# A change to a kernel

A Trainium2 kernel in Tile for eight cores. Each change is traced through the code before it is run; then its result is given, and at the end why.

## The inputs

From the reference program:

~~~python
kernel_name = 'mk_prb_d1_jaxref_r4_607e33'
_drawn_inputs = setup_float32
def setup_float32(seed: int=0):
    np.random.seed(seed)
    _w = jnp.asarray
    def _L0_attn_setup():
        import jax, jax.numpy as jnp
        import numpy as np
        EMBED_DIM = 256
        NUM_HEADS = 16
        HEAD_DIM = EMBED_DIM // NUM_HEADS
        SCALING = HEAD_DIM ** (-0.5)
        key = jax.random.key(0)
        k1, k2, k3, k4, k5 = jax.random.split(key, 5)
        B, S, E, H = (2, 512, EMBED_DIM, NUM_HEADS)
        x = jax.random.normal(k1, (B, S, E), dtype=jnp.float32)
        W_A = jax.random.normal(k2, (H, E), dtype=jnp.float32) * E ** (-0.5)
        W_V = jax.random.normal(k3, (E, E), dtype=jnp.float32) * E ** (-0.5)
        W_O = jax.random.normal(k4, (E, E), dtype=jnp.float32) * E ** (-0.5)
        b_O = jax.random.normal(k5, (E,), dtype=jnp.float32) * 0.01
        return {'x': x, 'W_A': W_A, 'W_V': W_V, 'W_O': W_O, 'b_O': b_O}
    _L0_attn_in = _L0_attn_setup()
    def _L0_ffn_setup():
        import jax, jax.numpy as jnp
        import numpy as np
        B, S, D, E, K = (4, 512, 256, 8, 2)
        H = 4 * D
        key = jax.random.key(0)
        k0, k1, k2, k3 = jax.random.split(key, 4)
        x = jax.random.normal(k0, (B, S, D), dtype=jnp.float32)
        router_w = jax.random.normal(k1, (E, D), dtype=jnp.float32) * 0.02
        w1 = jax.random.normal(k2, (E, H, D), dtype=jnp.float32) * 0.02
        w2 = jax.random.normal(k3, (E, D, H), dtype=jnp.float32) * 0.02
        return {'x': x, 'router_w': router_w, 'w1': w1, 'w2': w2}
    _L0_ffn_in = _L0_ffn_setup()
    _d = {'L0_attn_x': _L0_attn_in['x'], 'L0_attn_W_A': _L0_attn_in['W_A'], 'L0_attn_W_V': _L0_attn_in['W_V'], 'L0_attn_W_O': _L0_attn_in['W_O'], 'L0_attn_b_O': _L0_attn_in['b_O'], 'L0_ffn_router_w': _L0_ffn_in['router_w'], 'L0_ffn_w1': _L0_ffn_in['w1'], 'L0_ffn_w2': _L0_ffn_in['w2']}
    _x0 = _d['L0_attn_x']
    _d['L0_attn_x'] = jax.random.normal(jax.random.fold_in(jax.random.key(0), 1), (4, 1024, 256), dtype=_x0.dtype)
    del _x0
    return _d
def setup_float32(seed=0):
    import zlib
    import numpy as np
    out = dict(_drawn_inputs(seed))
    spreads = {}
    factors = {'L0_attn_W_A': 2.862, 'L0_attn_b_O': 5.825}
    for name, (base, spread) in spreads.items():
        noise = np.random.default_rng([zlib.crc32(name.encode()), seed]).standard_normal(out[name].shape)
        drawn = base * np.exp(spread * noise) if base else spread * noise
        out[name] = jnp.asarray(drawn.astype(out[name].dtype))
    for name, factor in factors.items():
        out[name] = (out[name] * factor).astype(out[name].dtype)
    return out
def setup_inputs():
    return {k: jnp.asarray(v).astype(jnp.bfloat16) for k, v in setup_float32(0).items()}
~~~

## The kernel

This version passes the check below. Lines that stand in the diff are not repeated here, as marked.

~~~python
# ... lines 1 to 12 stand in the diff
def kernel(tc, ins, outs):
    nc = tc.nc
    x = ins["L0_attn_x"]
# ... lines 16 to 315 stand in the diff
~~~

## The check

Each version is built for the chip and then run in the instruction-level simulator with its race detector on. The run must end, and the outputs must be finite and agree with the reference within bounds. A version can fail by a data race, a semaphore race, a deadlock, NaN or inf, wrong values, a read of memory that it has not written, or a refusal by the build. The simulator fills memory that was never written with NaN and refuses most reads of bytes that still belong to an earlier tile. Tile gives a tile its slot at its first write; tiles of one tag take their slots in the order in which the code first writes them, while other ready work may be reordered; a deadlock over slots is found when the kernel is built. The race detector takes semaphore waits and drains, with what follows from them, as order. Queue order serves between TensorE's matmuls and transposes, except in the row-tile case below; on another engine it does not order a compute instruction's write after an earlier compute instruction's read, whatever the distance. It also counts as data races, when nothing orders them, two engines on one PSUM bank and 32-partition quadrant, reads included; two matmuls from different row tiles of one tiling mode into one bank and quadrant; and two Pool instructions in which different Q7 cores both read or both write the same 16 partitions, the cores being counted from each operand's start partition. A wait on an engine's compute instruction covers its earlier compute instructions. Most reads of SBUF or PSUM bytes last written under another tensor's name are refused, padding included.

## Change 1, to the kernel above

~~~diff
--- before.py
+++ after.py
@@ -1,12 +1,15 @@
 import concourse.bass as bass
 import concourse.tile as tile
 from concourse import mybir
+from concourse.libnrt import PhysicalAddress, get_dma_mask_from_physical, logical_to_physical_core_id
 BF = mybir.dt.bfloat16
 F32 = mybir.dt.float32
+U32 = mybir.dt.uint32
 I32 = mybir.dt.int32
 ALU = mybir.AluOpType
 ACT = mybir.ActivationFunctionType
 AX = mybir.AxisListType
+ET = mybir.EngineType
 GROUPS = [list(range(8))]
 def input_shard_spec():
     return {"L0_attn_x": (("core_a", "core_b"), None, None)}
@@ -16,300 +19,379 @@
     WA, WV, WO, bO = ins["L0_attn_W_A"], ins["L0_attn_W_V"], ins["L0_attn_W_O"], ins["L0_attn_b_O"]
     RW, W1, W2 = ins["L0_ffn_router_w"], ins["L0_ffn_w1"], ins["L0_ffn_w2"]
     out = outs[0]
-    NG = 3
-    C = 64 * NG
-    NJ = 4 * NG
+    NG = 4
+    PE, DVE, AC, PL, SP = ET.PE, ET.DVE, ET.Activation, ET.Pool, ET.SP
     with (
         tc.tile_pool(name="const", bufs=1) as cp,
         tc.tile_pool(name="work", bufs=1) as wp,
         tc.tile_pool(name="small", bufs=1) as sp,
         tc.tile_pool(name="dram", bufs=1, space=bass.MemoryType.DRAM) as dp,
         tc.tile_pool(name="ptp", bufs=2, space=bass.MemoryType.PSUM) as ptp,
-        tc.tile_pool(name="pmm", bufs=6, space=bass.MemoryType.PSUM) as pmm,
+        tc.tile_pool(name="pmm", bufs=4, space=bass.MemoryType.PSUM) as pmm,
+        tc.tile_pool(name="pac", bufs=2, space=bass.MemoryType.PSUM) as pac,
+        tc.manual_schedule(engines={PE, DVE, AC, PL}),
     ):
-        pid = nc.partition_id()
-        par = pid % 2
         xb = wp.tile([128, 8, 256], BF, name="xb")
-        xo = wp.tile([128, 4, 256], BF, name="xo")
-        xv = x[0].rearrange("(q r p) f -> p q r f", r=2, p=128)
-        nc.sync.dma_start(out=xo[:], in_=xv[:, :, bass.ds(par, 1), :].rearrange("p q r f -> p (q r) f"))
+        xv = x[0].rearrange("(b p) f -> p b f", p=128)
         ra = wp.tile([24, 256], BF, name="ra")
         nc.scalar.dma_start(out=ra[0:8, :], in_=RW[:, :])
+        nc.sync.dma_start(out=xb[:, 0:4, :], in_=xv[:, 0:4, :])
         nc.scalar.dma_start(out=ra[8:24, :], in_=WA[:, :])
-        nc.sync.dma_start(out=xb[:], in_=x[0].rearrange("(b p) f -> p b f", p=128))
-        wv_s = wp.tile([128, 2, 256], BF, name="wv_s")
-        nc.scalar.dma_start(out=wv_s[:], in_=WV[:, :].rearrange("(t p) e -> p t e", p=128))
+        nc.scalar.dma_start(out=xb[:, 4:8, :], in_=xv[:, 4:8, :])
+        par_t = nc.tensor.partition_id() % 2
+        par_v = nc.vector.partition_id() % 2
+        par_p = nc.gpsimd.partition_id() % 2
+        pid = nc.sync.partition_id()
+        par_s = pid % 2
         w1_s = wp.tile([128, 8, 256], BF, name="w1_s")
         nc.sync.dma_start(out=w1_s[:], in_=W1[bass.ds(pid, 1)].rearrange("o (t p) d -> p (o t) d", p=128))
+        wv_s = wp.tile([128, 256], BF, name="wv_s")
+        nc.sync.dma_start(out=wv_s[:], in_=WV[bass.ds(par_s * 128, 128), :])
         w2_s = wp.tile([128, 2, 1024], BF, name="w2_s")
         nc.sync.dma_start(out=w2_s[:], in_=W2[bass.ds(pid, 1)].rearrange("o (t p) h -> p (o t) h", p=128))
         wo_s = wp.tile([128, 2, 256], BF, name="wo_s")
-        nc.scalar.dma_start(out=wo_s[:], in_=WO[:, :].rearrange("(t p) e -> p t e", p=128))
-        bo_s = wp.tile([1, 256], BF, name="bo_s")
-        nc.scalar.dma_start(out=bo_s[:], in_=bO[:].rearrange("(o f) -> o f", o=1))
-        ident = cp.tile([128, 128], BF, name="ident")
-        nc.gpsimd.memset(ident[:], 1.0)
-        nc.gpsimd.affine_select(out=ident[:], in_=ident[:], compare_op=ALU.is_equal, fill=0.0, base=0, pattern=[[-1, 128]], channel_multiplier=1)
-        flip = cp.tile([128, 128], BF, name="flip")
-        nc.gpsimd.memset(flip[:], 1.0)
-        nc.gpsimd.affine_select(out=flip[:], in_=flip[:], compare_op=ALU.is_equal, fill=0.0, base=-127, pattern=[[1, 128]], channel_multiplier=1)
-        upper = cp.tile([128, 128], BF, name="upper")
-        nc.gpsimd.memset(upper[:], 1.0)
-        nc.gpsimd.affine_select(out=upper[:], in_=upper[:], compare_op=ALU.is_gt, fill=0.0, base=0, pattern=[[1, 128]], channel_multiplier=-1)
+        nc.sync.dma_start(out=wo_s[:], in_=WO[:, :].rearrange("(t p) e -> p t e", p=128))
+        bo_s = wp.tile([1, 2, 256], BF, name="bo_s")
+        for t in range(2):
+            nc.sync.dma_start(out=bo_s[:, t, :], in_=bO[:].rearrange("(o f) -> o f", o=1))
+        def diag(dt, name, op, base, step, mult):
+            t = cp.tile([128, 128], dt, name=name)
+            nc.gpsimd.memset(t[:], 1.0)
+            nc.gpsimd.affine_select(out=t[:], in_=t[:], compare_op=op, fill=0.0, base=base, pattern=[[step, 128]], channel_multiplier=mult)
+            return t
+        ident = diag(BF, "ident", ALU.is_equal, 0, -1, 1)
         ones = cp.tile([128, 128], BF, name="ones")
         nc.vector.memset(ones[:], 1.0)
-        iot = cp.tile([128, C], BF, name="iot")
-        nc.gpsimd.iota(iot[:], pattern=[[1, C]], base=1, channel_multiplier=0, allow_small_or_imprecise_dtypes=True)
-        w8 = cp.tile([128, 8], F32, name="w8")
-        nc.gpsimd.iota(w8[:], pattern=[[-1, 8]], base=8, channel_multiplier=0, allow_small_or_imprecise_dtypes=True)
-        pi = cp.tile([128, 1], I32, name="pi")
-        nc.gpsimd.iota(pi[:], pattern=[[0, 1]], base=0, channel_multiplier=1)
-        nc.vector.tensor_single_scalar(pi[:], pi[:], 15, op=ALU.bitwise_and)
-        pf = cp.tile([128, 1], F32, name="pf")
-        nc.vector.tensor_copy(pf[:], pi[:])
-        slot = cp.tile([128, NJ], F32, name="slot")
-        nc.gpsimd.iota(slot[:], pattern=[[16, NJ]], base=1, channel_multiplier=0, allow_small_or_imprecise_dtypes=True)
-        nc.vector.tensor_scalar(slot[:], slot[:], pf[:, 0:1], None, op0=ALU.add)
         epst = cp.tile([128, 1], F32, name="epst")
         nc.vector.memset(epst[:], 1e-5)
-        def layernorm(src, dst, nb, nm):
-            st = sp.tile([128, nb, 6], F32, name=f"st_{nm}")
-            mv = sp.tile([128, nb, 2], F32, name=f"mv_{nm}")
-            rs = sp.tile([128, nb], F32, name=f"rs_{nm}")
-            for b in range(nb):
-                nc.vector.bn_stats(st[:, b, :], src[:, b, :])
-                nc.vector.bn_aggr(mv[:, b, :], st[:, b, :])
-            nc.scalar.activation(rs[:], mv[:, :, 1], ACT.Sqrt, bias=epst[:, 0:1])
-            nc.vector.reciprocal(rs[:], rs[:])
-            for b in range(nb):
-                nc.vector.tensor_scalar(dst[:, b, :], src[:, b, :], mv[:, b, 0:1], rs[:, b : b + 1], op0=ALU.subtract, op1=ALU.mult)
-        xno = wp.tile([128, 4, 256], BF, name="xno")
-        layernorm(xo, xno, 4, "o")
+        e8 = cp.tile([128, 8], F32, name="e8")
+        nc.gpsimd.iota(e8[:], pattern=[[1, 8]], base=0, channel_multiplier=0, allow_small_or_imprecise_dtypes=True)
+        upper = diag(BF, "upper", ALU.is_gt, 0, 1, -1)
+        iot = cp.tile([128, 96, 8], BF, name="iot")
+        nc.gpsimd.iota(iot[:], pattern=[[1, 96], [0, 8]], base=1, channel_multiplier=0, allow_small_or_imprecise_dtypes=True)
+        rst = sp.tile([24, 6], F32, name="rst")
+        rmv = sp.tile([24, 2], F32, name="rmv")
+        rhl = wp.tile([24, 2, 256], BF, name="rhl")
+        nc.vector.bn_stats(rst[:], ra[:])
+        nc.vector.bn_aggr(rmv[:], rst[:])
+        nc.vector.tensor_scalar(rhl[:, 0, :], ra[:], rmv[:, 0:1], None, op0=ALU.subtract)
+        nc.vector.scalar_tensor_tensor(rhl[:, 1, :], ra[:], rmv[:, 0:1], rhl[:, 0, :], op0=ALU.subtract, op1=ALU.subtract)
         tpr = ptp.tile([128, 1024], BF, name="tp")
-        for t in range(2):
-            nc.tensor.transpose(tpr[:, t * 24 : t * 24 + 24], ra[:, t * 128 : t * 128 + 128], ident[0:24, 0:24])
-        raT = wp.tile([128, 2, 24], BF, name="raT")
-        nc.vector.tensor_copy(raT[:], tpr[:, 0:48].rearrange("p (t n) -> p t n", t=2))
-        tpo = ptp.tile([128, 1024], BF, name="tp")
-        for q in range(4):
+        for dh in range(2):
+            for u in range(2):
+                k = dh * 2 + u
+                nc.tensor.transpose(tpr[:, k * 24 : k * 24 + 24], rhl[:, u, dh * 128 : dh * 128 + 128], ident[0:24, 0:24])
+        raT = wp.tile([128, 2, 48], BF, name="raT")
+        nc.scalar.copy(raT[:], tpr[:, 0:96].rearrange("p (t n) -> p t n", t=2))
+        row_t = (par_t * 4, 4 - par_t * 4)
+        row_v = (par_v * 4, 4 - par_v * 4)
+        st = sp.tile([128, 8, 6], F32, name="st")
+        mv = sp.tile([128, 8, 2], F32, name="mv")
+        rs = sp.tile([128, 8], F32, name="rs")
+        def stats(hf, q):
+            b = hf * 4 + q
+            nc.vector.bn_stats(st[:, b, :], xb[:, bass.ds(row_v[hf] + q, 1), :])
+            nc.vector.bn_aggr(mv[:, b, :], st[:, b, :])
+        def rstd(hf):
+            sl = slice(hf * 4, hf * 4 + 4)
+            nc.scalar.activation(rs[:, sl], mv[:, sl, 1], ACT.Sqrt, bias=epst[:, 0:1])
+            nc.vector.reciprocal(rs[:, sl], rs[:, sl])
+        xT = wp.tile([128, 2, 2, 512], BF, name="xT")
+        def x_transposes(hf):
+            tp = ptp.tile([128, 1024], BF, name="tp")
             for dh in range(2):
-                nc.tensor.transpose(tpo[:, (dh * 4 + q) * 128 : (dh * 4 + q + 1) * 128], xno[:, q, dh * 128 : dh * 128 + 128], ident[:])
-        xoT = wp.tile([128, 2, 512], BF, name="xoT")
-        nc.vector.tensor_copy(xoT[:].rearrange("p t n -> p (t n)"), tpo[:])
-        lgp = pmm.tile([128, 512], F32, name="mm")
-        lg = lgp[:, 0:32].rearrange("p (q e) -> p q e", e=8)
-        for q in range(4):
-            for dh in range(2):
-                nc.tensor.matmul(lg[:, q, :], lhsT=xoT[:, dh, q * 128 : q * 128 + 128], rhs=raT[:, dh, 0:8], start=(dh == 0), stop=(dh == 1))
+                for q in range(4):
+                    nc.tensor.transpose(tp[:, (dh * 4 + q) * 128 : (dh * 4 + q + 1) * 128], xb[:, bass.ds(row_t[hf] + q, 1), dh * 128 : dh * 128 + 128].rearrange("p o d -> p (o d)"), ident[:])
+            return tp
+        stats(0, 0)
+        stats(0, 1)
+        tpo = x_transposes(0)
+        nc.vector.tensor_copy(xT[:, 0, 0, :], tpo[:, 0:512])
+        nc.scalar.copy(xT[:, 0, 1, :], tpo[:, 512:1024])
+        tpx = x_transposes(1)
+        stats(0, 2)
+        stats(0, 3)
+        lgs = []
+        def logits(hf):
+            lg = pmm.tile([128, 512], F32, name="mm")
+            for q in range(4):
+                for dh in range(2):
+                    nc.tensor.matmul(lg[:, q * 48 : q * 48 + 48], lhsT=xT[:, hf, dh, q * 128 : q * 128 + 128], rhs=raT[:, dh, :], start=(dh == 0), stop=(dh == 1))
+            return lg[:, 0:192].rearrange("p (q n) -> p q n", q=4)
+        lgs.append(logits(0))
+        rstd_ = rstd
+        nc.scalar.activation(rs[:, 0:4], mv[:, 0:4, 1], ACT.Sqrt, bias=epst[:, 0:1])
+        for dh in range(2):
+            nc.scalar.copy(xT[:, 1, dh, :], tpx[:, dh * 512 : dh * 512 + 512])
         def s48(nm, dt=F32):
             return sp.tile([128, 4, 8], dt, name=nm)
-        def bc(ap):
-            return ap.unsqueeze(2).to_broadcast([128, 4, 8])
-        w8b = w8[:].unsqueeze(1).to_broadcast([128, 4, 8])
+        def bc(ap, shape=(128, 4, 8)):
+            return ap.unsqueeze(len(shape) - 1).to_broadcast(list(shape))
         l = s48("l")
-        nc.vector.tensor_copy(l[:], lg)
-        ohs = []
-        m1 = None
-        cur = l
-        for it in range(2):
-            m = sp.tile([128, 4], F32, name=f"m_{it}")
-            nc.vector.tensor_reduce(m[:], cur[:], axis=AX.X, op=ALU.max)
-            key = s48(f"key{it}")
-            nc.vector.tensor_tensor(key[:], cur[:], bc(m[:]), op=ALU.is_equal)
-            nc.vector.tensor_tensor(key[:], key[:], w8b, op=ALU.mult)
-            r = sp.tile([128, 4], F32, name=f"r_{it}")
-            nc.vector.tensor_reduce(r[:], key[:], axis=AX.X, op=ALU.max)
-            oh = s48(f"oh{it}")
-            nc.vector.tensor_tensor(oh[:], key[:], bc(r[:]), op=ALU.is_equal)
-            ohs.append(oh)
-            if it == 0:
-                m1 = m
-                l2 = s48("l2")
-                nc.vector.scalar_tensor_tensor(l2[:], oh[:], -3.0e38, l[:], op0=ALU.mult, op1=ALU.add)
-                cur = l2
+        lo8 = s48("lo8")
+        nc.vector.tensor_copy(lo8[:], lgs[0][:, :, 24:32])
+        nc.vector.tensor_tensor(l[:], lgs[0][:, :, 0:8], lo8[:], op=ALU.add)
+        mx = s48("mx")
+        ix = s48("ix", U32)
+        for q in range(4):
+            nc.vector.max(mx[:, q, :], l[:, q, :])
+        for q in range(4):
+            nc.vector.max_index(ix[:, q, :], mx[:, q, :], l[:, q, :])
+        ixf = sp.tile([128, 4, 2], F32, name="ixf")
+        nc.vector.tensor_copy(ixf[:], ix[:, :, 0:2])
+        oh = sp.tile([128, 4, 2, 8], F32, name="oh")
+        nc.vector.tensor_tensor(oh[:], e8[:].unsqueeze(1).unsqueeze(1).to_broadcast([128, 4, 2, 8]), ixf[:].unsqueeze(3).to_broadcast([128, 4, 2, 8]), op=ALU.is_equal)
         mask = s48("mask", BF)
-        nc.vector.tensor_tensor(mask[:], ohs[0][:], ohs[1][:], op=ALU.add)
+        nc.vector.tensor_tensor(mask[:], oh[:, :, 0, :], oh[:, :, 1, :], op=ALU.add)
+        nc.vector.reciprocal(rs[:, 0:4], rs[:, 0:4])
+        xn = wp.tile([128, 4, 256], BF, name="xn")
+        for q in range(4):
+            nc.gpsimd.tensor_scalar(xn[:, q : q + 1, :], xb[:, bass.ds(par_p * 4 + q, 1), :], mv[:, q, 0:1], rs[:, q : q + 1], op0=ALU.subtract, op1=ALU.mult)
         ppp = pmm.tile([128, 512], F32, name="mm")
-        pp = ppp[:, 0:32].rearrange("p (q e) -> p q e", e=8)
-        for b in range(3):
-            n = 3 - b
-            nc.tensor.matmul(pp[:, b + 1 : 4, :], lhsT=ones[:], rhs=mask[:, b : b + 1, :].to_broadcast([128, n, 8]), start=(b == 0), stop=False, skip_group_check=True)
-        nc.tensor.matmul(pp, lhsT=upper[:], rhs=mask[:], start=False, stop=True, skip_group_check=True)
-        posm = s48("posm")
-        nc.vector.scalar_tensor_tensor(posm[:], pp, 1.0, mask[:], op0=ALU.add, op1=ALU.mult)
-        P = wp.tile([128, 4, 8, C], BF, name="P")
-        for q in range(4):
-            for e in range(8):
-                nc.vector.tensor_scalar(P[:, q, e, :], iot[:], posm[:, q, e : e + 1], None, op0=ALU.is_equal)
-        xrs = []
-        for g in range(NG):
-            xs = wp.tile([128, 8, 2, 64], BF, name=f"xs{g}")
-            for dh in range(2):
-                ps = pmm.tile([128, 512], F32, name="mm")
-                for q in range(4):
-                    nc.tensor.matmul(ps[:], lhsT=xno[:, q, dh * 128 : dh * 128 + 128], rhs=P[:, q, :, g * 64 : g * 64 + 64], start=(q == 0), stop=(q == 3))
-                if dh == 0:
-                    nc.scalar.copy(xs[:, :, dh, :], ps[:].rearrange("p (e s) -> p e s", e=8))
-                else:
-                    nc.vector.tensor_copy(xs[:, :, dh, :], ps[:].rearrange("p (e s) -> p e s", e=8))
-            xr = wp.tile([128, 8, 2, 64], BF, name=f"xr{g}")
-            with tc.collective(replica_groups=GROUPS, shared_outs=[xr[:]], sems=1) as cc:
-                (rv,) = cc.sems
-                inc = cc.remote_dma_broadcast_einops(
-                    xr[:].rearrange("p r t s -> p r (t s)"), xs[:].rearrange("p r t s -> p r (t s)"), remote_sem=rv, rearrange="R P S F -> S P R F")
-                cc.wait_inc(rv, inc, acquire=[xr[:]])
-            xrs.append(xr)
-        gate = s48("gate")
-        nc.vector.tensor_tensor(gate[:], l[:], bc(m1[:]), op=ALU.subtract)
-        nc.scalar.activation(gate[:], gate[:], ACT.Exp)
-        ssum = sp.tile([128, 4], F32, name="ssum")
-        nc.vector.tensor_reduce(ssum[:], gate[:], axis=AX.X, op=ALU.add)
-        nc.vector.reciprocal(ssum[:], ssum[:])
-        nc.vector.tensor_tensor(gate[:], gate[:], mask[:], op=ALU.mult)
-        nc.vector.tensor_tensor(gate[:], gate[:], bc(ssum[:]), op=ALU.mult)
-        xnb = wp.tile([128, 8, 256], BF, name="xnb")
-        layernorm(xb, xnb, 8, "b")
-        xbT = wp.tile([128, 2, 1024], BF, name="xbT")
-        for dh in range(2):
-            tp = ptp.tile([128, 1024], BF, name="tp")
-            for b in range(8):
-                nc.tensor.transpose(tp[:, b * 128 : b * 128 + 128], xnb[:, b, dh * 128 : dh * 128 + 128], flip[:])
-            nc.vector.tensor_copy(xbT[:, dh, :], tp[:])
-        zps = []
-        for hf in range(2):
-            zp = pmm.tile([128, 512], F32, name="mm")
-            for dh in range(2):
-                nc.tensor.matmul(zp[0:16, :], lhsT=raT[:, dh, 8:24], rhs=xbT[:, dh, hf * 512 : hf * 512 + 512], start=(dh == 0), stop=(dh == 1))
-            zps.append(zp)
-        zm = sp.tile([16, 2], F32, name="zm")
-        for hf in range(2):
-            nc.vector.tensor_reduce(zm[:, hf : hf + 1], zps[hf][0:16, :], axis=AX.X, op=ALU.max)
-        zn = sp.tile([16, 1], F32, name="zn")
-        nc.vector.tensor_reduce(zn[:], zm[:], axis=AX.X, op=ALU.max)
-        nc.vector.tensor_scalar(zn[:], zn[:], -0.25, None, op0=ALU.mult)
-        ze = sp.tile([16, 1024], F32, name="ze")
-        zs = sp.tile([16, 2], F32, name="zs")
-        for hf in range(2):
-            nc.scalar.activation(ze[:, hf * 512 : hf * 512 + 512], zps[hf][0:16, :], ACT.Exp, bias=zn[:, 0:1], scale=0.25, accum_out=zs[:, hf : hf + 1])
-        zr = sp.tile([16, 1], F32, name="zr")
-        nc.vector.tensor_reduce(zr[:], zs[:], axis=AX.X, op=ALU.add)
-        nc.vector.reciprocal(zr[:], zr[:])
-        zsb = wp.tile([16, 1280], BF, name="zsb")
-        nc.vector.memset(zsb[:, 0:256], 0.0)
-        nc.vector.tensor_scalar(zsb[:, 256:1280].rearrange('h (b t) -> h b t', t=128), ze[:].rearrange('h (b t) -> h b t', t=128)[:, :, ::-1], zr[:, 0:1], None, op0=ALU.mult)
-        zb = dp.tile([16, 1408], BF, name="zb")
-        nc.sync.dma_start(out=zb[:, bass.ds((1 - par) * 128, 1280)], in_=zsb[:])
-        T = wp.tile([128, 16, 1024], BF, name="T")
-        zfull = zb[:]
-        for hq in range(4):
-            src = bass.AP(zfull.tensor, zfull.offset + hq * 4 * 1408 + 256 - 127, [[1, 128], [1408, 4], [1, 1024]])
-            nc.sync.dma_start(out=T[:, hq * 4 : hq * 4 + 4, :], in_=src)
-        wvT = wp.tile([128, 2, 256], BF, name="wvT")
-        woT = wp.tile([128, 2, 256], BF, name="woT")
-        for s_, d_ in ((wv_s, wvT), (wo_s, woT)):
-            tp = ptp.tile([128, 1024], BF, name="tp")
-            for t in range(2):
-                for u in range(2):
-                    nc.tensor.transpose(tp[:, u * 256 + t * 128 : u * 256 + t * 128 + 128], s_[:, t, u * 128 : u * 128 + 128], ident[:])
-            nc.vector.tensor_copy(d_[:].rearrange("p t n -> p (t n)"), tp[:, 0:512])
+        pp = ppp[:, 0:32].rearrange("p (h q e) -> p h q e", h=2, e=8)
+        maskv = mask[:].rearrange("p (h q) e -> p h q e", h=2)
+        nc.tensor.matmul(ppp[:, 0:32], lhsT=upper[:], rhs=mask[:], start=True, stop=False, skip_group_check=True)
+        nc.tensor.matmul(pp[:, :, 1, :], lhsT=ones[:], rhs=maskv[:, :, 0, :], start=False, stop=True, skip_group_check=True)
+        lgs.append(logits(1))
         w1T = wp.tile([128, 2, 1024], BF, name="w1T")
-        for dh in range(2):
+        def w1_trans(dh):
             tp = ptp.tile([128, 1024], BF, name="tp")
             for t in range(8):
                 nc.tensor.transpose(tp[:, t * 128 : t * 128 + 128], w1_s[:, t, dh * 128 : dh * 128 + 128], ident[:])
             nc.scalar.copy(w1T[:, dh, :], tp[:])
-        w2T = wp.tile([128, 8, 256], BF, name="w2T")
-        for k in range(2):
+        w1_trans(0)
+        posm = s48("posm", BF)
+        nc.vector.scalar_tensor_tensor(posm[:], ppp[:, 0:32].rearrange("p (q e) -> p q e", e=8), 1.0, mask[:], op0=ALU.add, op1=ALU.mult)
+        P = wp.tile([128, 4, 96, 8], BF, name="P")
+        def build_P(g):
+            hf, c = divmod(g, 2)
+            for q in (2 * hf, 2 * hf + 1):
+                nc.vector.tensor_tensor(P[:, q, c * 48 : c * 48 + 48, :], iot[:, c * 48 : c * 48 + 48, :], posm[:, q : q + 1, :].to_broadcast([128, 48, 8]), op=ALU.is_equal)
+        xs = [wp.tile([128, 8, 2, 48], BF, name=f"xs{g}") for g in range(NG)]
+        xr = [wp.tile([128, 8, 2, 48], BF, name=f"xr{g}") for g in range(NG)]
+        ys = [wp.tile([128, 3, 256], BF, name=f"y{g}") for g in range(NG)]
+        yr = [wp.tile([128, 3, 256], BF, name=f"yr{g}") for g in range(NG)]
+        attR = wp.tile([128, 512], BF, name="attR")
+        every = wp.tile([128, 2, 8, 512], BF, name="every")
+        nc.gpsimd.memset(every[:].rearrange("p a r f -> p (a r f)"), 0.0)
+        with tc.collective(replica_groups=GROUPS, shared_outs=[t[:] for t in (*xr, *yr, attR, every)], sems=11) as cc:
+            def p2p(sem, dst, src, target):
+                for arm in tc.SwitchCoreId([PL]):
+                    r = arm.logical % 8
+                    phys = logical_to_physical_core_id(arm.logical - r + target(r), arm.node_id_4)
+                    pa = PhysicalAddress.from_phys(phys, node_id=arm.node_id_4)
+                    cc.remote_dma(dst(r), src(r), remote_sem=sem, pid=pa.pnc, routing_id=pa.rid, dma_engine_mask=get_dma_mask_from_physical(arm.pa.phys, phys))
+            def dispatch(g):
+                hf, c = divmod(g, 2)
+                for dh in range(2):
+                    ps = pmm.tile([128, 512], F32, name="mm")
+                    for k in range(2):
+                        q = 2 * hf + k
+                        nc.tensor.matmul(ps[:, 0:384], lhsT=xn[:, q, dh * 128 : dh * 128 + 128], rhs=P[:, q, c * 48 : c * 48 + 48, :], start=(k == 0), stop=(k == 1))
+                    (nc.scalar.copy, nc.vector.tensor_copy)[dh](xs[g][:, :, dh, :], ps[:, 0:384].rearrange("p (s e) -> p e s", e=8))
+                inc = cc.remote_dma_broadcast_einops(
+                    xr[g][:].rearrange("p r t s -> p r (t s)"), xs[g][:].rearrange("p r t s -> p r (t s)"), remote_sem=cc.sems[g], rearrange="R P S F -> S P R F")
+                cc.wait_inc(cc.sems[g], inc, acquire=[xr[g][:]])
+            build_P(0)
+            build_P(1)
+            dispatch(0)
+            build_P(2)
+            dispatch(1)
+            w1_trans(1)
+            build_P(3)
+            dispatch(2)
+            dispatch(3)
+            for q in range(4):
+                stats(1, q)
+            nc.scalar.activation(rs[:, 4:8], mv[:, 4:8, 1], ACT.Sqrt, bias=epst[:, 0:1])
+            nc.vector.reciprocal(rs[:, 4:8], rs[:, 4:8])
+            identF = diag(F32, "identF", ALU.is_equal, 0, -1, 1)
+            flip = diag(BF, "flip", ALU.is_equal, -127, 1, 1)
+            zlo = sp.tile([128, 4, 8], F32, name="zlo")
+            zf = sp.tile([128, 8, 8], F32, name="zf")
+            for hf in range(2):
+                zh = zf[:, bass.ds(row_v[hf], 4), :]
+                nc.vector.tensor_copy(zlo[:], lgs[hf][:, :, bass.ds(par_v * 8 + 32, 8)])
+                nc.vector.tensor_tensor(zlo[:], lgs[hf][:, :, bass.ds(par_v * 8 + 8, 8)], zlo[:], op=ALU.add)
+                nc.vector.tensor_tensor(zh, zlo[:], bc(rs[:, hf * 4 : hf * 4 + 4]), op=ALU.mult)
+            zps = []
+            for hf in range(2):
+                zp = pmm.tile([128, 512], F32, name="mm")
+                for q in range(4):
+                    nc.tensor.matmul(zp[0:8, q * 128 : q * 128 + 128], lhsT=zf[:, hf * 4 + q, :], rhs=identF[:], start=True, stop=True)
+                zps.append(zp)
+            zm = sp.tile([8, 2], F32, name="zm")
+            for hf in range(2):
+                nc.vector.tensor_reduce(zm[:, hf : hf + 1], zps[hf][0:8, :], axis=AX.X, op=ALU.max)
+            zn = sp.tile([8, 1], F32, name="zn")
+            nc.vector.tensor_reduce(zn[:], zm[:], axis=AX.X, op=ALU.max)
+            nc.vector.tensor_scalar(zn[:], zn[:], -0.25, None, op0=ALU.mult)
+            ze = sp.tile([8, 1024], F32, name="ze")
+            zs = sp.tile([8, 2], F32, name="zs")
+            for hf in range(2):
+                nc.scalar.activation(ze[:, hf * 512 : hf * 512 + 512], zps[hf][0:8, :], ACT.Exp, bias=zn[:, 0:1], scale=0.25, accum_out=zs[:, hf : hf + 1])
+            zr = sp.tile([8, 1], F32, name="zr")
+            nc.vector.tensor_reduce(zr[:], zs[:], axis=AX.X, op=ALU.add)
+            nc.vector.reciprocal(zr[:], zr[:])
+            zsb = wp.tile([8, 1152], BF, name="zsb")
+            nc.vector.memset(zsb[:, 1024:1152], 0.0)
+            nc.vector.tensor_scalar(zsb[:, 0:1024], ze[:, ::-1], zr[:, 0:1], None, op0=ALU.mult)
+            zb = dp.tile([8, 1152], BF, name="zb")
+            nc.sync.dma_start(out=zb[:], in_=zsb[:])
+            zfull = zb[:]
+            T = [wp.tile([128, 2, 1024], BF, name=f"T{i}") for i in range(4)]
+            for i in range(4):
+                src = bass.AP(zfull.tensor, zfull.offset + i * 2 * 1152, [[1, 128], [1152, 2], [1, 1024]])
+                nc.sync.dma_start(out=T[i][:], in_=src)
+            gate = s48("gate")
+            nc.vector.tensor_tensor(gate[:], l[:], bc(mx[:, :, 0]), op=ALU.subtract)
+            nc.vector.tensor_tensor(gate[:], gate[:], bc(rs[:, 0:4]), op=ALU.mult)
+            nc.scalar.activation(gate[:], gate[:], ACT.Exp)
+            ssum = sp.tile([128, 4], F32, name="ssum")
+            nc.vector.tensor_reduce(ssum[:], gate[:], axis=AX.X, op=ALU.add)
+            nc.vector.reciprocal(ssum[:], ssum[:])
+            nc.vector.tensor_tensor(gate[:], gate[:], mask[:], op=ALU.mult)
+            nc.vector.tensor_tensor(gate[:], gate[:], bc(ssum[:]), op=ALU.mult)
+            w2T = wp.tile([128, 8, 256], BF, name="w2T")
+            for k in range(2):
+                tp = ptp.tile([128, 1024], BF, name="tp")
+                for hb in range(4):
+                    for dh in range(2):
+                        h0 = (k * 4 + hb) * 128
+                        nc.tensor.transpose(tp[:, hb * 256 + dh * 128 : hb * 256 + dh * 128 + 128], w2_s[:, dh, h0 : h0 + 128], ident[:])
+                nc.scalar.copy(w2T[:, k * 4 : k * 4 + 4, :].rearrange("p t n -> p (t n)"), tp[:])
+            vst = sp.tile([128, 6], F32, name="vst")
+            vmv = sp.tile([128, 2], F32, name="vmv")
+            wvc = wp.tile([128, 256], BF, name="wvc")
+            nc.vector.bn_stats(vst[:], wv_s[:])
+            nc.vector.bn_aggr(vmv[:], vst[:])
+            nc.vector.tensor_scalar(wvc[:], wv_s[:], vmv[:, 0:1], None, op0=ALU.subtract)
+            wvT = wp.tile([128, 2, 128], BF, name="wvT")
+            woT = wp.tile([128, 2, 256], BF, name="woT")
             tp = ptp.tile([128, 1024], BF, name="tp")
-            for hb in range(4):
-                for dh in range(2):
-                    h0 = (k * 4 + hb) * 128
-                    nc.tensor.transpose(tp[:, hb * 256 + dh * 128 : hb * 256 + dh * 128 + 128], w2_s[:, dh, h0 : h0 + 128], ident[:])
-            nc.scalar.copy(w2T[:, k * 4 : k * 4 + 4, :].rearrange("p t n -> p (t n)"), tp[:])
-        v = wp.tile([128, 8, 256], BF, name="v")
-        for b2 in range(4):
-            ps = pmm.tile([128, 512], F32, name="mm")
-            for bb in range(2):
-                b = b2 * 2 + bb
-                for dh in range(2):
-                    nc.tensor.matmul(ps[:, bb * 256 : bb * 256 + 256], lhsT=xbT[:, dh, b * 128 : b * 128 + 128], rhs=wvT[:, dh, :], start=(dh == 0), stop=(dh == 1))
-            nc.scalar.copy(v[:, b2 * 2 : b2 * 2 + 2, :].rearrange("p t n -> p (t n)"), ps[:])
-        posb = sp.tile([128, 4, 128], BF, name="posb")
-        gatb = sp.tile([128, 4, 128], BF, name="gatb")
-        for src, dst in ((posm, posb), (gate, gatb)):
-            nc.vector.tensor_copy(dst[:].rearrange("p q (e a) -> p (q e) a", a=16), src[:].rearrange("p q e -> p (q e)").unsqueeze(2).to_broadcast([128, 32, 16]))
-        posT = wp.tile([128, 512], F32, name="posT")
-        gatT = wp.tile([128, 512], F32, name="gatT")
-        for src, dst in ((posb, posT), (gatb, gatT)):
-            ps = pmm.tile([128, 512], F32, name="mm")
-            for q in range(4):
-                nc.tensor.matmul(ps[:, q * 128 : q * 128 + 128], lhsT=src[:, q, :], rhs=ident[:], start=True, stop=True)
-            nc.vector.tensor_copy(dst[:], ps[:])
-        PgT = wp.tile([128, NJ, 512], BF, name="PgT")
-        for j in range(NJ):
-            nc.vector.scalar_tensor_tensor(PgT[:, j, :], posT[:], slot[:, j : j + 1], gatT[:], op0=ALU.is_equal, op1=ALU.mult)
-        att_sb = wp.tile([128, 4, 256], BF, name="att_sb")
-        for hh in range(2):
-            at = pmm.tile([128, 512], F32, name="mm")
-            atv = at[:].rearrange("p (h q d) -> p h q d", h=8, q=4)
-            for h8 in range(8):
-                h = hh * 8 + h8
-                for k in range(7, -1, -1):
-                    q0 = max(0, k // 2)
-                    if 2 * q0 + 1 - k < 0:
-                        q0 += 1
-                    n = 4 - q0
-                    j0 = 2 * q0 + 1 - k
-                    vv = v[:].rearrange("p (j r) f -> p j r f", r=2)[:, j0 // 2 : j0 // 2 + n, j0 % 2, h * 16 : h * 16 + 16]
-                    nc.tensor.matmul(atv[:, h8, q0:4, :], lhsT=T[:, h, k * 128 : k * 128 + 128], rhs=vv, start=(k == 7), stop=(k == 0), skip_group_check=True)
-            nc.vector.tensor_copy(att_sb[:, :, hh * 128 : hh * 128 + 128].rearrange("p q (h d) -> p h q d", d=16), atv)
-        attT = wp.tile([128, 2, 512], BF, name="attT")
-        tp = ptp.tile([128, 1024], BF, name="tp")
-        for q in range(4):
-            for f in range(2):
-                nc.tensor.transpose(tp[:, f * 512 + q * 128 : f * 512 + q * 128 + 128], att_sb[:, q, f * 128 : f * 128 + 128], ident[:])
-        nc.vector.tensor_copy(attT[:].rearrange("p t n -> p (t n)"), tp[:])
-        yrs = []
-        for g in range(NG):
-            hT = wp.tile([128, 8, 512], BF, name=f"hT{g % 2}")
-            for hb in range(8):
+            for u in range(2):
+                nc.tensor.transpose(tp[:, u * 128 : u * 128 + 128], wvc[:, u * 128 : u * 128 + 128], ident[:])
+            for u in range(2):
+                fo = (par_t * 128, 128 - par_t * 128)[u]
+                for t in range(2):
+                    nc.tensor.transpose(tp[:, 256 + u * 256 + t * 128 : 256 + u * 256 + t * 128 + 128], wo_s[:, t, bass.ds(fo, 128)], ident[:])
+            nc.vector.tensor_copy(wvT[:].rearrange("p t n -> p (t n)"), tp[:, 0:256])
+            nc.vector.tensor_copy(woT[:].rearrange("p t n -> p (t n)"), tp[:, 256:768])
+            v = wp.tile([128, 8, 128], BF, name="v")
+            for hf in range(2):
+                ps = pmm.tile([128, 512], F32, name="mm")
+                for q in range(4):
+                    for dh in range(2):
+                        nc.tensor.matmul(ps[:, q * 128 : q * 128 + 128], lhsT=xT[:, hf, dh, q * 128 : q * 128 + 128], rhs=wvT[:, dh, :], start=(dh == 0), stop=(dh == 1))
+                nc.vector.tensor_tensor(v[:, bass.ds(row_v[hf], 4), :], ps[:].rearrange("p (q f) -> p q f", q=4), bc(rs[:, hf * 4 : hf * 4 + 4], (128, 4, 128)), op=ALU.mult)
+            pi = cp.tile([128, 1], I32, name="pi")
+            nc.gpsimd.iota(pi[:], pattern=[[0, 1]], base=0, channel_multiplier=1)
+            nc.vector.tensor_single_scalar(pi[:], pi[:], 15, op=ALU.bitwise_and)
+            pf = cp.tile([128, 1], F32, name="pf")
+            nc.vector.tensor_copy(pf[:], pi[:])
+            slot = cp.tile([128, 6], F32, name="slot")
+            nc.gpsimd.iota(slot[:], pattern=[[16, 6]], base=1, channel_multiplier=0, allow_small_or_imprecise_dtypes=True)
+            nc.vector.tensor_scalar(slot[:], slot[:], pf[:, 0:1], None, op0=ALU.add)
+            xres = wp.tile([128, 4, 256], F32, name="xres")
+            nc.gpsimd.tensor_copy(xres[:], xb[:, bass.ds(par_p * 4, 4), :])
+            posb = sp.tile([128, 4, 128], BF, name="posb")
+            gatb = sp.tile([128, 4, 128], BF, name="gatb")
+            for src, dst in ((posm, posb), (gate, gatb)):
+                nc.vector.tensor_copy(dst[:].rearrange("p q (e a) -> p (q e) a", a=16), src[:].rearrange("p q e -> p (q e)").unsqueeze(2).to_broadcast([128, 32, 16]))
+            posT = wp.tile([128, 512], F32, name="posT")
+            gatT = wp.tile([128, 512], F32, name="gatT")
+            for src, dst in ((posb, posT), (gatb, gatT)):
+                ps = pmm.tile([128, 512], F32, name="mm")
+                for q in range(4):
+                    nc.tensor.matmul(ps[:, q * 128 : q * 128 + 128], lhsT=src[:, q, :], rhs=ident[:], start=True, stop=True)
+                nc.vector.tensor_copy(dst[:], ps[:])
+            PgT = wp.tile([128, 2, 6, 256], BF, name="PgT")
+            def build_PgT(hf):
+                for j in range(6):
+                    sl = slice(hf * 256, hf * 256 + 256)
+                    nc.vector.scalar_tensor_tensor(PgT[:, hf, j, :], posT[:, sl], slot[:, j : j + 1], gatT[:, sl], op0=ALU.is_equal, op1=ALU.mult)
+            build_PgT(0)
+            hT = [wp.tile([128, 8, 384], BF, name=f"hT{g}") for g in range(NG)]
+            def ffn1(g, hb):
                 ps = pmm.tile([128, 512], F32, name="mm")
                 for dh in range(2):
-                    nc.tensor.matmul(ps[:], lhsT=w1T[:, dh, hb * 128 : hb * 128 + 128], rhs=xrs[g][:, :, dh, :], start=(dh == 0), stop=(dh == 1))
-                nc.scalar.activation(
-                    hT[:, hb, :].rearrange("p (j r a) -> p r j a", j=4, r=8), ps[:].rearrange("p (r j a) -> p r j a", r=8, j=4), ACT.Gelu)
-            y = wp.tile([128, 4, 256], BF, name=f"y{g}")
-            for j2 in range(2):
+                    nc.tensor.matmul(ps[:, 0:384], lhsT=w1T[:, dh, hb * 128 : hb * 128 + 128], rhs=xr[g][:, :, dh, :], start=(dh == 0), stop=(dh == 1))
+                nc.scalar.activation(hT[g][:, hb, :].rearrange("p (j r a) -> p r j a", j=3, r=8), ps[:, 0:384].rearrange("p (r j a) -> p r j a", r=8, j=3), ACT.Gelu)
+            def ffn2(g, j):
                 ps = pmm.tile([128, 512], F32, name="mm")
-                for jj in range(2):
-                    j = j2 * 2 + jj
-                    for hb in range(8):
-                        nc.tensor.matmul(ps[:, jj * 256 : jj * 256 + 256], lhsT=hT[:, hb, j * 128 : j * 128 + 128], rhs=w2T[:, hb, :], start=(hb == 0), stop=(hb == 7))
-                nc.vector.tensor_copy(y[:, j2 * 2 : j2 * 2 + 2, :].rearrange("p t n -> p (t n)"), ps[:])
-            yr = wp.tile([128, 4, 256], BF, name=f"yr{g}")
-            with tc.collective(replica_groups=GROUPS, shared_outs=[yr[:]], sems=1) as cc:
-                (rv,) = cc.sems
-                inc = cc.remote_dma_broadcast_einops(yr[:], y[:], remote_sem=rv, rearrange="R (S a) j f -> S (R a) j f")
-                cc.wait_inc(rv, inc, acquire=[yr[:]])
-            yrs.append(yr)
-        o = wp.tile([128, 4, 256], BF, name="o")
-        for q2 in range(2):
-            fp = pmm.tile([128, 512], F32, name="mm")
-            nc.tensor.matmul(fp[:], lhsT=ident[:], rhs=xo[:, q2 * 2 : q2 * 2 + 2, :], start=True, stop=False, skip_group_check=True)
-            for qq in range(2):
-                q = q2 * 2 + qq
-                dst = fp[:, qq * 256 : qq * 256 + 256]
-                nc.tensor.matmul(dst, lhsT=ones[0:1, :], rhs=bo_s[:], start=False, stop=False, skip_group_check=True)
-                for f in range(2):
-                    nc.tensor.matmul(dst, lhsT=attT[:, f, q * 128 : q * 128 + 128], rhs=woT[:, f, :], start=False, stop=False, skip_group_check=True)
-                for j in range(NJ):
-                    nc.tensor.matmul(dst, lhsT=PgT[:, j, q * 128 : q * 128 + 128], rhs=yrs[j // 4][:, j % 4, :], start=False, stop=(j == NJ - 1), skip_group_check=True)
-            nc.vector.tensor_copy(o[:, q2 * 2 : q2 * 2 + 2, :].rearrange("p t n -> p (t n)"), fp[:])
-        every = wp.tile([128, 8, 1024], BF, name="every")
-        with tc.collective(replica_groups=GROUPS, shared_outs=[every[:]], sems=1) as cc:
-            (rv,) = cc.sems
-            inc = cc.remote_dma_broadcast_einops(every[:], o[:].rearrange("p q f -> p (q f)"), remote_sem=rv, repeat="R p f -> S p R f")
-            cc.wait_inc(rv, inc, acquire=[every[:]])
-        ov = out.rearrange("b (q r p) f -> b r p q f", r=2, p=128)
-        for r in range(8):
-            nc.sync.dma_start(out=ov[r // 2, r % 2], in_=every[:, r, :].rearrange("p (q f) -> p q f", q=4))
+                for hb in range(8):
+                    nc.tensor.matmul(ps[:, 0:256], lhsT=hT[g][:, hb, j * 128 : j * 128 + 128], rhs=w2T[:, hb, :], start=(hb == 0), stop=(hb == 7))
+                nc.vector.tensor_copy(ys[g][:, j, :], ps[:, 0:256])
+                if j == 2:
+                    inc = cc.remote_dma_broadcast_einops(yr[g][:], ys[g][:], remote_sem=cc.sems[4 + g], rearrange="R (S a) j f -> S (R a) j f")
+                    cc.wait_inc(cc.sems[4 + g], inc, acquire=[yr[g][:]])
+            att_sb = wp.tile([128, 8, 128], BF, name="att_sb")
+            def attn(hh):
+                at = pac.tile([128, 512], F32, name="acc")
+                atv = at[:].rearrange("p (h q d) -> p h q d", h=4, q=8)
+                for h4 in range(4):
+                    h = hh * 4 + h4
+                    for k in range(7, -1, -1):
+                        nc.tensor.matmul(atv[:, h4, k:8, :], lhsT=T[h // 2][:, h % 2, 896 - k * 128 : 1024 - k * 128], rhs=v[:, 0 : 8 - k, h * 16 : h * 16 + 16], start=(k == 7), stop=(k == 0), skip_group_check=True)
+                nc.vector.tensor_copy(att_sb[:, :, hh * 64 : hh * 64 + 64].rearrange("p q (h d) -> p h q d", d=16), atv)
+            attO = wp.tile([128, 512], BF, name="attO")
+            attS = wp.tile([128, 512], BF, name="attS")
+            def att_finish():
+                tp = ptp.tile([128, 1024], BF, name="tp")
+                for b in range(8):
+                    nc.tensor.transpose(tp[:, b * 128 : b * 128 + 128], att_sb[:, b, :], flip[:])
+                nc.vector.tensor_copy(attS[:], tp[:, bass.ds(512 - par_v * 512, 512)])
+                nc.vector.tensor_copy(attO[:], tp[:, bass.ds(par_v * 512, 512)])
+                p2p(cc.sems[8], lambda r: attR[:], lambda r: attS[:], lambda r: r ^ 1)
+                cc.wait_inc(cc.sems[8], 16, acquire=[attR[:]])
+            o = [wp.tile([128, 512], BF, name=f"o{hf}") for hf in range(2)]
+            fin = {}
+            def comb_att(hf):
+                fin[hf] = pac.tile([128, 512], F32, name="acc")
+                nc.tensor.matmul(fin[hf][:], lhsT=ones[0:1, :], rhs=bo_s[:].rearrange("p t f -> p (t f)"), start=True, stop=False, skip_group_check=True)
+                for k in range(2):
+                    q = 2 * hf + k
+                    for u, a in enumerate((attO, attR)):
+                        nc.tensor.matmul(fin[hf][:, k * 256 : k * 256 + 256], lhsT=a[:, q * 128 : q * 128 + 128], rhs=woT[:, u, :], start=False, stop=False, skip_group_check=True)
+            def comb_ffn(g):
+                hf, c = divmod(g, 2)
+                for k in range(2):
+                    for j in range(3):
+                        nc.tensor.matmul(fin[hf][:, k * 256 : k * 256 + 256], lhsT=PgT[:, hf, c * 3 + j, k * 128 : k * 128 + 128], rhs=yr[g][:, j, :], start=False, stop=(c == 1 and j == 2), skip_group_check=True)
+            def finish(hf):
+                nc.vector.tensor_tensor(o[hf][:].rearrange("p (k f) -> p k f", k=2), fin[hf][:].rearrange("p (k f) -> p k f", k=2), xres[:, 2 * hf : 2 * hf + 2, :], op=ALU.add)
+                p2p(cc.sems[9 + hf], lambda r: every[:, hf, r, :], lambda r: o[hf][:], lambda r: 0)
+                cc.wait_inc(cc.sems[9 + hf], 96, acquire=[every[:, hf]])
+                ov = out.rearrange("b (r h q p) f -> h b r p q f", r=2, h=2, p=128)
+                for r in range(8):
+                    nc.sync.dma_start(out=ov[hf, r // 2, r % 2], in_=every[:, hf, r, :].rearrange("p (q f) -> p q f", q=2))
+            for hb in range(8):
+                ffn1(0, hb)
+            for hb in range(8):
+                ffn1(1, hb)
+                if hb in (2, 4, 6):
+                    ffn2(0, hb // 2 - 1)
+            build_PgT(1)
+            attn(0)
+            attn(1)
+            for hb in range(8):
+                ffn1(2, hb)
+                if hb in (2, 4, 6):
+                    ffn2(1, hb // 2 - 1)
+                if hb == 0:
+                    att_finish()
+            for hb in range(8):
+                ffn1(3, hb)
+                if hb in (2, 4, 6):
+                    ffn2(2, hb // 2 - 1)
+                if hb == 4:
+                    comb_att(0)
+                    comb_ffn(0)
+                    comb_ffn(1)
+                    finish(0)
+            for j in range(3):
+                ffn2(3, j)
+            comb_att(1)
+            comb_ffn(2)
+            comb_ffn(3)
+            finish(1)
~~~

### Trace

1. The diff, hunk by hunk.
   - Imports and constants: `PhysicalAddress`, `get_dma_mask_from_physical`, `U32`, `ET`.
   - Pools: `pmm` 6→4, `pac` 2 added, and `manual_schedule` on PE, DVE, ACT and Pool.
   - Inputs: `xb` is loaded in two halves. `xo` is gone. `wv_s` is halved by parity, and `bo_s` is doubled.
   - Router: weights are centred and split into high and low (`rhl`, `raT`). Logits come from raw x (`xT`, `lgs`). Top-2 uses `max`/`max_index`.
   - Dispatch: four groups of 48 slots (`P`, `xs`, `xr`), on `cc.sems[0..3]`.
   - Attention: 8 heads per core, with an exchange `attS`→`attR` on `cc.sems[8]`.
   - FFN: `hT`, `ys`, `yr`, on `cc.sems[4..7]`.
   - Output: `o`→`every` by `p2p` on `cc.sems[9..10]`, with `every` memset to 0. This replaces the broadcast of `o`.

2. Space. PSUM holds `ptp` 2 + `pmm` 4 + `pac` 2 = 8 banks, and each tile is 2 KiB, so it fits exactly. In SBUF the largest tiles are `hT` 4×6144 = 24 KiB, `T` 16 KiB, `every` 16 KiB, `P` 6 KiB and `PgT` 6 KiB. The old `T` (32 KiB) and old `P` (12 KiB) are gone. No limit is near.

3. Can `pmm` deadlock? `lgs[0]`, `ppp` and `lgs[1]` take three slots, and the first dispatch `ps` takes the fourth. `lgs` live until the `zlo` reads, which come after dispatch. `ppp` is freed by the `posm` read, which precedes `build_P(0)`. The eight dispatch tiles therefore alternate over two free slots, each freed by its copy to `xs`. The `zps` pair is written after `zf`, which is the last reader of `lgs`. With slots taken from a free pool this closes. For `pac`, `attn(0)` and `attn(1)` are copied into `att_sb` before `fin[0]` needs a slot, so that closes too.

4. Router indexing. The transpose with `k = dh * 2 + u` puts high weights at columns 0..23 and low weights at 24..47. `lgs[0][:, :, 24:32]` is the low part of the router rows, and `par_v * 8 + 32` is the low part of the W_A rows. Centring the weights gives x·(w−mean w) = (x−mean x)·w, and the missing factor `rs` is positive, so top-2 is unchanged. `gate` multiplies by `rs[:, 0:4]` before Exp. `lo8` and `zlo` are copied to SBUF first, so no VectorE instruction takes two PSUM tensors; the Trainium skill says the second would read as zeros. Closed.

5. Positions and capacity. The `upper` matmul covers 32 columns with `start=True`. The `ones` matmul then adds block 0 of each half to block 1. `posm` is at most 256, exact in bf16. There are 96 slots per half of 256 tokens, with a mean load of 256·2/8 = 64. The spread is about 7 plus some unevenness between experts, so overflow is unlikely.

6. Dispatch and return layout. For g=0: hf=0, c=0, and slots 0..47 go through 384-column matmuls. For g=3: hf=1, c=1, and slots 48..95. `hT` column j·128+r·16+a becomes row r·16+a of `ys`, and after the exchange row e·16+a of `yr`. `slot[:, j]` = 16j+1+a with j = c·3+jj matches. Broadcast waits use the returned `inc`. Closed.

7. Attention indexing. `zsb[j]` = a[1023−j], followed by 128 zeros. `T[p,c]` = a[1023−p−c]. For k=7 columns 0..127 give a[1023−p−m]; for k=0 columns 896..1023 give a[127−p−m], with zeros from index 1024 on. The largest index read is 127+1023 = 1150, below 1152, so every byte was written. Row m is reversed, and `flip` undoes that in `att_finish`. `woT` u=0 holds the core's own heads and u=1 the peer's. Closed.

8. The pair exchange. `p2p(cc.sems[8], ..., lambda r: r ^ 1)` makes core 0 send to 1 and 1 to 0, with the same for each pair. Each core therefore receives exactly one transfer and waits for 16. This fixes the scale: one remote DMA means 16 on the receiver's semaphore, consistent with the skill's account of why a DMA increments by 16.

9. The final gather uses the same helper: `p2p(cc.sems[9 + hf], lambda r: every[:, hf, r, :], lambda r: o[hf][:], lambda r: 0)`. With `target(r)` = 0, `arm.logical - r + target(r)` is core 0 of the group for every arm. Core 0 sends to core 0, core 3 to core 0, core 7 to core 0. Arrivals per half are 8·16 = 128 on core 0 and nothing on cores 1 to 7.

10. Against this stands `cc.wait_inc(cc.sems[9 + hf], 96, acquire=[every[:, hf]])`, which is outside any `SwitchCoreId` arm, so all eight cores execute it. Is there another source of increments for `cc.sems[9]` on cores 1 to 7? Sems 0..3 and 4..7 belong to the broadcasts, 8 to the pair, and 10 to hf=1. No other line names 9. On cores 1 to 7 the value stays 0 against a wait for 96. The output DMAs that acquire `every[:, 0]` on those cores never start.

11. Does the memset of `every` rescue them? It gives the bytes values, so no unwritten memory would be read, but it raises no semaphore. The wait remains.

12. On core 0, 96 is six of eight transfers' worth. Increments of eight independent senders can fill 96 in many combinations, so rows of two senders may still be in flight when `ov[hf, r // 2, r % 2]` is read. The skill warns that an intermediate value does not say which bytes have landed. This is a semaphore race, or a data race on `every`, on core 0. It can only be reported if core 0 reaches the wait with the detector looking at it; the starvation on seven cores holds on every schedule.

13. Remaining places. `bo_s` is two written halves read as one row of 512. `xres` is written by Pool before `finish`. `stats(1, q)` precedes the second Sqrt. Nothing further is found.

14. Weighing. The certain fault is the wait of step 10: seven cores wait for 96 on a semaphore that nobody raises for them, whatever the schedule. The under-count on core 0 (96 of 128) is the second fault and could be flagged first as a semaphore race. How the builder accounts for a remote count is not shown, so a small chance remains that 96 is met everywhere. The forecast is a hang at `cc.wait_inc(cc.sems[9 + hf], 96, ...)`.

Verdict before the run: it deadlocks (chance of passing: 8 in 100).

### Result

The version deadlocked.

~~~text
concourse.bass_interp.DeadlockException: Deadlock detected!
 Core 3 deadlocked waiting for Sem110 (collective_9_88), sem=0 is_ge 96 in instruction I-9023
 Core 3 deadlocked waiting for Sem97 (barrier_Pool_Activation_PE_DVE_SP_release), sem=0 is_ge 1 in instruction I-5387
~~~

## Trying a fix

Step 10 found it: core 3 waits for 96 on Sem110, at 0, because `lambda r: 0` sends every row to core 0. All eight cores write `out` from `every`, so each needs all rows; a broadcast supplies them and its own returned count.

~~~diff
--- before.py
+++ after.py
@@ -361,6 +361,6 @@
             def finish(hf):
                 nc.vector.tensor_tensor(o[hf][:].rearrange("p (k f) -> p k f", k=2), fin[hf][:].rearrange("p (k f) -> p k f", k=2), xres[:, 2 * hf : 2 * hf + 2, :], op=ALU.add)
-                p2p(cc.sems[9 + hf], lambda r: every[:, hf, r, :], lambda r: o[hf][:], lambda r: 0)
-                cc.wait_inc(cc.sems[9 + hf], 96, acquire=[every[:, hf]])
+                inc = cc.remote_dma_broadcast_einops(every[:, hf], o[hf][:], remote_sem=cc.sems[9 + hf], repeat="R p f -> S p R f")
+                cc.wait_inc(cc.sems[9 + hf], inc, acquire=[every[:, hf]])
                 ov = out.rearrange("b (r h q p) f -> h b r p q f", r=2, h=2, p=128)
                 for r in range(8):
~~~

Each sender now adds to every receiver's semaphore, and the wait takes the returned total, so no core starves and none reads early. The views `[128, 8, 512]` and `[128, 512]` fit the einops pattern the earlier kernel used. No space or semaphore is added. The risk is a broadcast into a slice of `every`, or a value or race fault that the deadlock hid; both weigh less than the closed count. Chance of passing: 79 in 100.

The patched version passed the check.

The run confirms that broadcasting `o[hf]` and waiting for the returned `inc` ends the starvation; the patched version was not run on a chip. The patch cures the fault. It gives up the sends to core 0 alone, and the `memset` of `every` becomes redundant, since the eight senders fill every row. "so each needs all rows" is not shown: the deadlock proves only a missing count. The run leaves 96 untested.

## Why change 1 failed

By the tools' rules `cc.wait_inc`, as called here, holds no engine: the cores that announce a count owe it before later reads of the acquired buffer, here the output DMAs over `every[:, hf]`. The kernel before the change was safe because its broadcast had every sender raise every receiver's semaphore, and it waited for the count returned.

The code settles that a chip would be harmed too: those increments are never sent to cores 1 to 7, so a run there would hang (not run).

The trace in hindsight. The forecast was right. Steps 9 and 10 decided it: every target is core 0, and nothing else raises that semaphore elsewhere. Step 10's "all eight cores execute it" and step 14's "a hang at `cc.wait_inc(cc.sems[9 + hf], 96, ...)`" misplace the wait: that line only announces the count and executes nothing, and the later reads of `every[:, hf]` wait for it.

Step 8, "one remote DMA means 16", fits the count announced for the pair exchange, but was generalised without a printed line. Step 9, "8·16 = 128 on core 0", rests on it, and so does step 12, "96 is six of eight transfers' worth". Each send's `dma_engine_mask` is computed from its two cores, and the count per pair is not printed. The second fault is thus unsupported; the patched version drops these sends and cannot settle it.

Step 3, "`zf`, which is the last reader of `lgs`": the line writing `zf` reads `zlo`; the last reader of `lgs` is the add into `zlo`.

To carry over. When a change replaces a broadcast with sends to one core, count arrivals on each core separately and check that each announces only what it receives. Do not carry the increment announced for one core pair over to another when the engine mask depends on the pair.
